# A change to a kernel

A Trainium2 kernel in Tile. Each change is traced through the code before it is run; then its result is given, and at the end why.

## The inputs

From the reference program:

~~~python
kernel_name = 'mk_gnn_preln_d1_gnn_r8_ca77dd'
_drawn_inputs = setup_inputs
def setup_inputs(seed: int=0):
    np.random.seed(seed)
    _w = jnp.asarray
    def _rec_inputs():
        import jax
        import jax.numpy as jnp
        _gk = jax.random.key(seed)
        x = -0.000202 + 1 * jax.random.normal(jax.random.fold_in(_gk, 1), (6250, 128), jnp.float32)
        src = jax.random.randint(jax.random.fold_in(_gk, 2), (200000,), 0, 6250, jnp.int32)
        dst = jnp.minimum((6250 * jax.random.uniform(jax.random.fold_in(_gk, 3), (200000,)) ** 2.0).astype(jnp.int32), 49999)
        _o = jnp.argsort(dst, stable=True)
        src = src[_o]
        dst = dst[_o]
        edge_attr_20 = jax.random.uniform(jax.random.fold_in(_gk, 11), (200000, 20), jnp.float32, 0.0, 1)
        edge_weight1 = jax.random.uniform(jax.random.fold_in(_gk, 13), (200000, 1), jnp.float32, 0.0, 1)
        return (x, src, dst, edge_attr_20, edge_weight1)
    x, src, dst, edge_attr_20, edge_weight1 = _rec_inputs()
    def _L0_gnn_setup():
        import jax, jax.numpy as jnp
        import numpy as np
        N_ATOMS = 6250
        N_PAIRS = 200000
        F = 128
        NF = 128
        RBF = 20
        LOG2 = float(np.log(2.0))
        def shifted_softplus(x):
            return jax.nn.softplus(x) - LOG2
        key = jax.random.key(seed)
        ks = jax.random.split(key, 12)
        inv = lambda n: 1.0 / np.sqrt(n)
        return {'atomic_embedding': jax.random.normal(ks[0], (N_ATOMS, F), jnp.float32), 'pair_indices': jax.random.randint(ks[1], (2, N_PAIRS), 0, N_ATOMS, jnp.int32), 'f_ij': jax.random.uniform(ks[2], (N_PAIRS, RBF), jnp.float32), 'f_ij_cutoff': jax.random.uniform(ks[3], (N_PAIRS, 1), jnp.float32), 'W_in': jax.random.normal(ks[4], (F, NF), jnp.float32) * inv(F), 'W_f1': jax.random.normal(ks[5], (RBF, NF), jnp.float32) * inv(RBF), 'b_f1': jnp.zeros((NF,), jnp.float32), 'W_f2': jax.random.normal(ks[6], (NF, NF), jnp.float32) * inv(NF), 'b_f2': jnp.zeros((NF,), jnp.float32), 'W_o1': jax.random.normal(ks[7], (NF, F), jnp.float32) * inv(NF), 'b_o1': jnp.zeros((F,), jnp.float32), 'W_o2': jax.random.normal(ks[8], (F, F), jnp.float32) * inv(F), 'b_o2': jnp.zeros((F,), jnp.float32)}
    _L0_gnn_all = _L0_gnn_setup()
    _L0_gnn_in = {k: v for k, v in _L0_gnn_all.items() if k in ('W_in', 'W_f1', 'b_f1', 'W_f2', 'b_f2', 'W_o1', 'b_o1', 'W_o2', 'b_o2')}
    del _L0_gnn_all
    return {'x': x, 'src': src, 'dst': dst, 'edge_attr_20': edge_attr_20, 'edge_weight1': edge_weight1, 'L0_gnn_W_in': _L0_gnn_in['W_in'], 'L0_gnn_W_f1': _L0_gnn_in['W_f1'], 'L0_gnn_b_f1': _L0_gnn_in['b_f1'], 'L0_gnn_W_f2': _L0_gnn_in['W_f2'], 'L0_gnn_b_f2': _L0_gnn_in['b_f2'], 'L0_gnn_W_o1': _L0_gnn_in['W_o1'], 'L0_gnn_b_o1': _L0_gnn_in['b_o1'], 'L0_gnn_W_o2': _L0_gnn_in['W_o2'], 'L0_gnn_b_o2': _L0_gnn_in['b_o2']}
def setup_inputs(seed=0):
    import zlib
    import numpy as np
    out = dict(_drawn_inputs(seed))
    spreads = {'L0_gnn_b_f1': (0.0, 0.1),
     'L0_gnn_b_f2': (0.0, 0.1),
     'L0_gnn_b_o1': (0.0, 0.1),
     'L0_gnn_b_o2': (0.0, 0.1)}
    factors = {}
    for name, (base, spread) in spreads.items():
        noise = np.random.default_rng([zlib.crc32(name.encode()), seed]).standard_normal(out[name].shape)
        drawn = base * np.exp(spread * noise) if base else spread * noise
        out[name] = jnp.asarray(drawn.astype(out[name].dtype))
    for name, factor in factors.items():
        out[name] = (out[name] * factor).astype(out[name].dtype)
    return out
~~~

## The kernel

This version passes the check below. Parts that the changes do not touch are left out, as marked.

~~~python
from contextlib import ExitStack
import concourse.bass as bass
import concourse.tile as tile
from concourse import mybir
from concourse._compat import with_exitstack
F32 = mybir.dt.float32
BF16 = mybir.dt.bfloat16
I32 = mybir.dt.int32
I16 = mybir.dt.int16
F16 = mybir.dt.float16
AF = mybir.ActivationFunctionType
ALU = mybir.AluOpType
AX = mybir.AxisListType
PSUM = bass.MemoryType.PSUM
DRAM = bass.MemoryType.DRAM
SP = mybir.EngineType.SP
EPS = 1e-5
P = 128
SC = 1024
SEG = 512
GRP = 16
CAP = 32
# ... lines 23 to 37 stand in the diff
    "over_pe": (1, "PE1"), "over_out": (1, "PE1"), "over_idx": (5, "DM"), "over_dg": (6, "L"), "over_row": (6, "PE2"),
    "over_eq": (1, "D0"), "over_sum": (8, "PE2"), "over_copy": (1, "A0"), "over_ji": (2, "DM"), "over_int": (3, "AX"),
    "so0": (-4, "D2"), "so1": (-2, "D2"), "so2": (-1, "DR"), "evac": (1, "DM"), "unit": (0, "PE2"), "rk_group": (-6, "DR"),
    "rk_local": (-2, "D2"), "rk_count": (-5, "PE2"), "rk_own": (-4, "D0"), "rk_over": (-2, "PE2"), "rk_slot": (-1, "D1"),
    "stat": (-1, "DR"), "rs0": (0, "AX"), "norm": (0, "D2"), "tp": (1, "PE2"), "relu": (2, "AE"), "mm": (2, "PE1"),
    "x1": (3, "L"), "rm": (3, "D0"), "x2": (3, "A2"), "x3": (4, "DR"), "fmax": (-4, "D2"), "f1": (0, "A1"),
    "f2": (0, "D2"), "f3": (1, "A2"), "f4": (1, "D2"), "l_eq": (1, "DM"), "l_count": (2, "PE2"), "l_dup": (1, "D0"),
    "l_scan": (1, "D1"), "l_before": (1, "PE2"), "l_index": (1, "D0"), "l_id": (2, "DR"), "l_place": (4, "PE2"),
    "l_take": (1, "D0"), "l_dg": (0, "AE"), "l_same": (1, "D0"), "l_sum": (1, "PE2"), "l_copy": (1, "L"),
    "l_ji": (1, "DM"), "l_int": (4, "L"),
}
UCLASS = 0
LSHIFT = 0
MAGIC = 12582912.0
BIG = 1024
SW = 16
LEARLY = 12
# ... lines 55 to 60 stand in the diff
PREP_GAP = 9
TAIL_AHEAD = 5
WIN = 21
WSEG = 256
HB = 64
NR = 3 * WIN
NACC = 4
FPARTS = ((0, 3), (3, 2), (5, 1))
CQ = 16
EARLY_N = 256
ZMAX = 60.0
HALF_AT = 64
@with_exitstack
def tile_gnn(ctx: ExitStack, tc: tile.TileContext, x, fB, cT, srcT, srcr, srci, dstr, win_, wf1, wf2, bias, bo1c, wo1,
             wo2, consts, ident, cmap, out, n_edges):
    nc = tc.nc
    N = out.shape[0]
    NP = x.shape[0]
    NB, RB, BE = fB.shape
    EP = NB * BE
    KF = 6 * RB
    K1 = KF + 3
    FE = RB * BE // P
    NSC = EP // SC
    HALF = NSC // 2
    spread = big(NSC)
    NCH = -(-n_edges // P)
    NQ = -(-NCH // 4)
    NPT = NP // P
    groups = node_groups(NP)
    tgroups = [(g * 512, min(4, (NP - g * 512) // P)) for g in range(-(-NP // 512))]
    NG = len(groups)
    caps = base_caps(NP, NSC)
    ACC_R = NP + P
    GN = NP // GRP
    ZR = 10 if ACC_R % 10 == 0 else 1
    ZEARLY = 3
    K1_END, K2_END, K3_END = 0, 16, 100
    Z2, Z3 = range(ZR), range(14, 14 + 3 * ZR, 3)
    mpq = sorted_quads(NQ)
    mpi = {q: n for n, q in enumerate(mpq)}
    ulist = unit_list(mpq)
    units = {u[0] for u in ulist}
    mbufs = [max(len(qs) + sum(q > qs[-1] and q + 4 <= i for q in mpq) for i, s, n, qs in ulist if s // 2 == j)
             for j in range(2)]
    splain = [q for q in range(NQ) if q not in mpi]
    plain = {q: n for n, q in enumerate(splain)}
    NS = len(splain)
    SR = -(-NS // 2)
    LB, LE = listed(NS) if spread else (0, 0)
    CE = min(128, EP // P) if spread else EP // P
    CB = min(4 * NS + 64, EP // P) if spread else 0
    lend = splain[LE - 1] if LE else 0
    scat = [0] * (NQ + 60)
    for q in splain:
        scat[q + (2 if LB <= plain[q] < LE else 4)] += min(4, NCH - 4 * q)
    NW = -(-(LE - LB) // SW)
    LR = P * NW
    ZL = ACC_R // ZR // P
    wsize = [min(SW, LE - LB - SW * w) for w in range(NW)]
    wend = [splain[LB + SW * w + wsize[w] - 1] for w in range(NW)]
    wlag = [LLAG] * (NW - 1) + [LASTLAG]
    for w in range(NW):
        scat[wend[w] + wlag[w] + 4] += 1
    for q in mpq[1::2] + mpq[-1:] * (len(mpq) % 2):
        scat[q + 10] += 1
    RET = max(120, sum(scat) - 64)
    ret_at = min(i for i in range(len(scat)) if sum(scat[:i + 1]) >= RET)
    cp = ctx.enter_context(tc.tile_pool(name="cp", bufs=1))
    dp = ctx.enter_context(tc.tile_pool(name="dp", bufs=1, space=DRAM))
    pg = ctx.enter_context(tc.tile_pool(name="pg", bufs=2))
    edge = ctx.enter_context(ExitStack())
    ld = edge.enter_context(tc.tile_pool(name="ld", bufs=3))
    wk = edge.enter_context(tc.tile_pool(name="wk", bufs=2))
    sp_ = edge.enter_context(tc.tile_pool(name="sp", bufs=4))
    ps = edge.enter_context(tc.tile_pool(name="ps", bufs=2, space=PSUM))
    accs = []
    for k in range(NACC):
        a_ = dp.tile([ACC_R + LR, P], F32, name=f"acc{k}")
        accs.append(a_)
    tab = dp.tile([NP * 3, P], BF16, name="tab")
# ... lines 142 to 162 left out
    accT = cp.tile([P, NP], F32, name="accT")
    zero = cp.tile([P, ACC_R // ZR], F32, name="zero")
    wgtb = cp.tile([P, 1], BF16, name="wgtb")
    iotw = cp.tile([P, GN // 2 + SLOTS], F16, name="iot")
    iot = iotw[:, GN // 2:]
# ... lines 168 to 246 left out
        hps = ps.tile([P, 4, P], F32, tag="B", name="hps", bufs=4)
# ... lines 248 to 257 left out
        xps = ps.tile([P, 4, P], F32, tag="B", name="xps", bufs=4)
# ... lines 259 to 284 left out
        del pst[g]
    def fb_load(b):
        t_ = ld.tile([P, FE], F32, tag="fb", name="fb", bufs=2)
        nc.sync.dma_start(t_, fB[b].rearrange("r e -> (r e)").rearrange("(p e) -> p e", p=P))
        fst[b] = {"f": t_}
    def fb_1(b):
        f3 = wk.tile([P, 3, FE], BF16, tag="f3", name="f3", bufs=2)
        nc.scalar.copy(f3[:, 0], fst[b]["f"])
        fst[b]["f3"] = f3
    def fb_max(b):
        nc.vector.tensor_reduce(fmax[:, b:b + 1], fst[b]["f"] if b in fst else late["fb"], axis=AX.X, op=ALU.max, apply_absolute_value=True)
    def fb_2(b):
        fr = wk.tile([P, FE], F32, tag="fr", name="fr", bufs=1)
        nc.vector.tensor_tensor(fr, fst[b]["f"], fst[b]["f3"][:, 0], op=ALU.subtract)
        fst[b]["fr"] = fr
    def fb_3(b):
        nc.scalar.copy(fst[b]["f3"][:, 1], fst[b]["fr"])
    def fb_4(b):
        f3 = fst[b]["f3"]
        nc.vector.tensor_tensor(f3[:, 2], fst[b]["fr"], f3[:, 1], op=ALU.subtract)
        nc.sync.dma_start(fsd[b].rearrange("g (p e) -> p g e", p=P), f3)
        late["fb"] = fst.pop(b)["f"]
    def seg_of(s):
        return SEG if spread and s < HALF else WSEG
    def load_sc(s):
        pp, hh, nh = s % HALF, s // HALF, min(SC, NQ * SEG - s * SC) // SEG
        top = caps[s]
        u = s % 2
        if u == 0:
            late["rb"] = ld.tile([P, 2, SEG], BF16, tag="rb", name="rb", bufs=2)
        rb, ft = late["rb"], fts[s // 2 % len(fts)]
        if s < 2 or u == 0:
            c = 1 if s < 2 else 2
            n = min(c * SC, NQ * SEG - s * SC)
            b, o = s * SC // BE, s * SC % BE
            for g, m in FPARTS:
                nc.sync.dma_start(ft[g * RB:(g + m) * RB, u * SC:u * SC + n],
                                  fsd[b, :m].rearrange("g (r e) -> (g r) e", r=RB)[:, o:o + n])
            for j in range(2):
                nc.sync.dma_start(rb[j * HB:(j + 1) * HB, u:u + c], reld[s:s + c, j * SEG:(j + 1) * SEG].unsqueeze(0)
                                  .to_broadcast([HB, c, SEG]))
        wn = ld.tile([P, 2, P], BF16, tag="wn", name="wn")
        m = SEG // seg_of(s)
        _, regs = nc.values_load_multi_w_load_instructions(
            base_3[pp:pp + 1, hh, 0:m * nh], engines=[SP], min_val=0, max_val=3 * top,
            skip_runtime_bounds_check_because="three times a place clamped on the chip to [0, top]")
        for k in range(m * nh):
            j, c = divmod(k, m)
            nc.sync.dma_start(wn[j * HB:j * HB + NR, c, :], tab[bass.ds(regs[k], NR), :])
        loads[s] = (ft[:, u * SC:(u + 1) * SC], rb[:, u], wn)
    def s1_pe(q):
        ft = loads[q // 2][0]
        j = q % 2
        z = ps.tile([P, 512], F32, tag="A", name="z", bufs=4)
        nc.tensor.matmul(z, ws, ft[:K1, j * SEG:(j + 1) * SEG], start=True, stop=True)
        st.setdefault(q, {})["z"] = z
    def s1_exp(q):
        a = wk.tile([P, 512], F32, tag="e", name="a", bufs=3)
        nc.scalar.activation(a, st[q]["z"], AF.Exp)
        st[q]["a"] = a
    def s1_ln(q):
        a = st[q]["a"]
        nc.scalar.activation(a, a, AF.Ln, bias=half, scale=0.5)
    def s1_oh(q):
        if q % 2 == 0:
            rb = loads[q // 2][1]
            oh = wk.tile([P, 512], BF16, tag="oh", name="oh")
            v = slice(0, min(2, NQ - q) * HB)
            nc.vector.tensor_scalar(oh[v], rb[v], rowid[v], None, op0=ALU.is_equal)
            late["oh"] = oh
        st[q]["oh"] = late["oh"]
    sbs = {}
    def sb_load(k):
        n = min(2, NS - 2 * k) * SEG
        t_ = ld.tile([P, 2 * SEG], I16, tag="sb", name="sb", bufs=4)
        nc.sync.dma_start(t_[:, :n], src16[k:k + 1, :n].to_broadcast([P, n]))
        sbs[k] = t_
    def plainq(q):
        return q not in mpi and not LB <= plain[q] < LE
    def s1_eq(q):
# ... lines 365 to 372 stand in the diff
        for b in range(2):
            nc.vector.tensor_tensor(eq[:, 2 * b:2 * b + 2],
                                    v[:, 2 * b * P:2 * (b + 1) * P].rearrange("p (i t) -> p t i", t=2),
                                    srcT_sb[:, n * 4 + 2 * b:n * 4 + 2 * b + 2].unsqueeze(2).to_broadcast([P, 2, P]),
                                    op=ALU.is_equal)
        st[q]["eq"] = eq
    lst = {}
    def l_base(w):
        return ACC_R + P * (NW - 1 - w)
    def l_eq(k):
        n = 2 * k
        eq = wk.tile([P, 4, P, 2], BF16, tag="eql", name="eql", bufs=2)
        nc.vector.tensor_tensor(eq, sbs.pop(k).rearrange("p (b i t) -> p b i t", b=4, t=2),
                                srcT_sb[:, n * 4:n * 4 + 8].rearrange("p (b t) -> p b t", t=2).unsqueeze(2)
                                .to_broadcast([P, 4, P, 2]), op=ALU.is_equal)
        lst["eq", k] = eq
    def l_count(g):
        t = ps.tile([P, 512], F32, tag="B", name="lcnt", bufs=4)
        for k in range(2):
            eq = lst.pop(("eq", 2 * g + k))
            for c in range(8):
                nc.tensor.matmul(t[:, 8 * k + c:8 * k + c + 1], eq[:, c // 2, :, c % 2], wgtb, start=True, stop=True)
        lst["cnt", g] = t
    def l_dup(w, g):
        if g == 0:
            lst["dup", w] = sp_.tile([P, 4 * SW], F32, tag="ldup", name="ldup", bufs=2)
        gg = (LB + SW * w) // 4 + g
        nc.vector.tensor_scalar(lst["dup", w][:, 16 * g:16 * g + 16], lst.pop(("cnt", gg))[:, :16], wgt2, None,
                                op0=ALU.is_ge)
    def l_scan(w):
        n = 4 * wsize[w]
        dup = lst["dup", w][:, :n]
        j = sp_.tile([P, 4 * SW], F32, tag="lj", name="lj", bufs=1)[:, :n]
        nc.vector.tensor_tensor_scan(j, dup, dup, 0.0, op0=ALU.add, op1=ALU.max)
        jd = sp_.tile([P, 4 * SW], BF16, tag="ljd", name="ljd", bufs=1)[:, :n]
        nc.vector.tensor_tensor(jd, j, dup, op=ALU.mult)
        tot = sp_.tile([P, 1], BF16, tag="ltot", name="ltot", bufs=1)
        nc.vector.tensor_copy(tot, j[:, n - 1:])
        lst["j", w], lst["jd", w], lst["tot", w] = j, jd, tot
    def l_before(w):
        t = ps.tile([P, 512], F32, tag="B", name="lpre", bufs=4)
        nc.tensor.matmul(t[:, 0:1], tri, lst.pop(("tot", w)), start=True, stop=True)
        lst["pre", w] = t
    def l_index(w):
        n0 = 4 * (LB + SW * w)
        n = 4 * wsize[w]
        dup, j, pre = lst.pop(("dup", w))[:, :n], lst.pop(("j", w)), lst.pop(("pre", w))[:, 0:1]
        row = sp_.tile([P, 4 * SW], F32, tag="lrow", name="lrow", bufs=1)[:, :n]
        nc.vector.tensor_scalar(row, j, pre, None, op0=ALU.add)
        oh = sp_.tile([P, P + LCAP + 1], BF16, tag="loh", name="loh", bufs=1)
        nc.vector.tensor_scalar(oh[:, :P + LCAP], iotl, pre, None, op0=ALU.is_equal)
        bad = sp_.tile([P, 4 * SW], F32, tag="lbad", name="lbad", bufs=1)[:, :n]
        nc.vector.tensor_scalar(bad, row, float(P), None, op0=ALU.is_gt)
        nc.vector.scalar_tensor_tensor(bad, j, float(LCAP), bad, op0=ALU.is_gt, op1=ALU.max)
        nc.vector.tensor_scalar(row, row, float(l_base(w) - 1), None, op0=ALU.add)
        nc.vector.scalar_tensor_tensor(j, row, trash, bad, op0=ALU.subtract, op1=ALU.mult)
        nc.vector.tensor_tensor(row, row, j, op=ALU.subtract)
        nc.vector.tensor_tensor(row, row, dup, op=ALU.mult)
        ji = sp_.tile([P, 4 * SW], I32, tag="lji", name="lji", bufs=2)[:, :n]
        nc.vector.tensor_tensor(ji, row, srcT_sb[:, n0:n0 + n], op=ALU.max)
        nc.vector.tensor_tensor(dropT[:, n0:n0 + n], bad, dup, op=ALU.mult)
        lst["ji", w], lst["oh", w] = ji, oh
    def l_id(w):
        n0 = 4 * (LB + SW * w)
        jd = lst.pop(("jd", w))
        own = sp_.tile([P, LCAP], F32, tag="lown", name="lown", bufs=1)
        n = 4 * wsize[w]
        t = wk.tile([P, 4 * SW], BF16, tag="lsel", name="lsel", bufs=1)[:, :n]
        for k in range(LCAP):
            nc.vector.scalar_tensor_tensor(t, jd, float(k + 1), srcT_sb[:, n0:n0 + n], op0=ALU.is_equal,
                                           op1=ALU.mult, accum_out=own[:, k:k + 1])
        two = sp_.tile([P, LCAP, 2], BF16, tag="ltwo", name="ltwo", bufs=1)
        nc.vector.tensor_copy(two[:, :, 0], own)
        nc.vector.tensor_tensor(two[:, :, 1], own, two[:, :, 0], op=ALU.subtract)
        lst["two", w] = two
    def l_place(w):
        t = ps.tile([P, 512], F32, tag="B", name="lid", bufs=4)
        oh, two = lst.pop(("oh", w)), lst.pop(("two", w))
        for k in range(LCAP):
            o = LCAP - 1 - k
# ... lines 453 to 468 left out
    def l_same(j):
        eq = wk.tile([P, P], F32, tag="leq", name="leq", bufs=1)
        nc.vector.tensor_scalar(eq, mp["L", j].pop("row")[:, :P], idl[:, j:j + 1], None, op0=ALU.is_equal)
        mp["L", j]["eq"] = eq
    def l_sum(j):
        t = ps.tile([P, 512], F32, tag="B", name="lsum", bufs=4)
        for k in range(NACC):
            nc.tensor.matmul(t[:, :P], mp["L", j]["eq"], lst["m", j][:, k], start=(k == 0), stop=(k == NACC - 1))
        nc.tensor.matmul(t[:, P:P + 1], mp["L", j]["eq"], wgt, start=True, stop=True)
# ... lines 478 to 512 left out
    def s2_m(q):
        if q in mpi:
# ... lines 515 to 521 left out
    def s3_pe(q):
# ... lines 523 to 526 left out
        for h in range(2):
            pp = ps.tile([P, 2, 256], F32, tag="B", name="pp", bufs=4)
            for c in range(2):
                k = 2 * h + c
                nc.tensor.matmul(pp[:, c, :129], st[q]["eq"][:, k, :], m[:, k, :129], start=True, stop=True)
# ... lines 532 to 578 left out
    def rank_group(r):
        qs = mpq[RKQ * r:RKQ * r + RKQ]
        nc4 = 4 * len(qs)
        srcf = wk.tile([P, 4 * RKQ], F32, tag="srcf", name="srcf", bufs=1)
        o = 4 * (NS + RKQ * r)
        nc.vector.tensor_scalar(srcf[:, :nc4], srcT_sb[:, o:o + nc4], float(GN // 2), None, op0=ALU.subtract)
        srcf = srcf[:, :nc4]
        cnt = wk.tile([P, 4 * RKQ], F32, tag="cnt", name="cnt", bufs=1)[:, :nc4]
        nc.vector.tensor_scalar(cnt, srcf, 1.0 / GN, 0.5 / GN, op0=ALU.mult, op1=ALU.add)
# ... lines 588 to 592 left out
        rk[r] = {"G": G[:, :nc4], "n": nc4, "qs": qs, "srcf": srcf, "cnt": cnt}
    def rank_local(r):
        nc4 = rk[r]["n"]
        ext = exts[r % 2]
        nc.vector.scalar_tensor_tensor(ext[:, :nc4, 1], rk[r]["cnt"], float(-GN), rk[r]["srcf"], op0=ALU.mult,
# ... lines 598 to 617 left out
        t = ps.tile([P, 512], F32, tag="B", name="rkp", bufs=4)
# ... lines 619 to 623 left out
        nc.vector.tensor_reduce(rank, rk[r]["ps"][:, :n * GRP].rearrange("p (x g) -> p x g", g=GRP), axis=AX.X,
                                op=ALU.max)
# ... lines 626 to 629 left out
        t = ps.tile([P, 512], F32, tag="B", name="rko", bufs=4)
# ... lines 631 to 649 left out
    def perm_oh(q):
        r, j = divmod(mpi[q], RKQ)
# ... lines 652 to 667 left out
    def part_ext(q):
        r, j = divmod(mpi[q], RKQ)
# ... lines 670 to 672 left out
        t = ps.tile([P, 512], F32, tag="B", name="pq", bufs=4)
# ... lines 674 to 677 left out
    def perm_out(q, k):
        h, s = divmod(k, 2)
        if s == 0:
            mp[q]["sg", h] = wk.tile([P, 2, MW], BF16, tag="eq", name="sg", bufs=3)
# ... lines 682 to 689 left out
    def over_pe(q):
        qs = mpq[mpi[q] // 2 * 2:mpi[q] + 1]
        t = ps.tile([P, 512], F32, tag="B", name="po", bufs=4)
        for p in qs:
            for c in range(4):
                nc.tensor.matmul(t[:, :PW], mp[p]["pm"][:, c, GRP * BCAP:], high(mp[p]["pt"][:, c:c + 1, :PW])[:, 0],
                                 start=(p == qs[0] and c == 0), stop=(p == q and c == 3))
        mp[q]["po"] = t
    def over_out(q):
        nc.scalar.copy(mos[mpi[q] // 2 % 2][:, :PW], mp[q].pop("po")[:, :PW])
    def over_idx(q):
        mo = mos[mpi[q] // 2 % 2]
        so = sp_.tile([P, 1], F32, tag="ovs", name="ovs", bufs=5)
        nc.vector.scalar_tensor_tensor(so, mo[:, PW - 1:PW], float(GN), mo[:, PW - 2:PW - 1], op0=ALU.mult, op1=ALU.add)
# ... lines 704 to 708 left out
    def over_row(q):
        t = ps.tile([P, 512], F32, tag="B", name="orow", bufs=4)
        if q in mpi:
            mo = mos[mpi[q] // 2 % 2]
# ... lines 713 to 718 left out
    def over_eq(q):
        eq = wk.tile([P, P], BF16, tag="oeq", name="oeq", bufs=1)
        nc.vector.tensor_scalar(eq, mp[q].pop("row")[:, :P], mp[q]["so"], None, op0=ALU.is_equal)
        mp[q]["eq"] = eq
    def over_sum(q):
        t = ps.tile([P, 512], F32, tag="B", name="osum", bufs=4)
        mo = mos[mpi[q] // 2 % 2]
        nc.tensor.matmul(t[:, :P + 4], mp[q]["eq"], mo[:, 2 * P:], start=True, stop=False)
        nc.tensor.matmul(t[:, :P], mp[q]["eq"], mo[:, P:2 * P], start=False, stop=False)
        nc.tensor.matmul(t[:, :P], mp[q]["eq"], mo[:, :P], start=False, stop=True)
# ... lines 729 to 742 left out
    def unit_oh(s, qs, h):
        for q in qs[h * len(qs) // 3:(h + 1) * len(qs) // 3]:
            so = wk.tile([P, GN], BF16, tag="so", name="so", bufs=RND + 2)
            w = mp[q]["ms", s // 2][:, s % 2].bitcast(F32)
            nc.vector.tensor_scalar(so, iotw[:, :GN], w[:, 3 * P // 2:3 * P // 2 + 1], None, op0=ALU.is_equal)
            mp[q]["oh", s] = so
    un = {}
    def unit_pe(s, qs, half):
# ... lines 751 to 753 left out
                t = ps.tile([P, 512], F32, tag="B", name="un", bufs=4)
                un[s].append(t)
        ts = un[s]
        n = (len(qs) + 1) // 2
        for q in qs[n:] if half else qs[:n]:
            for k in range(3):
                for g in range(4):
                    v = slice(g * CAP, (g + 1) * CAP)
                    nc.tensor.matmul(ts[g][:, :GN], mp[q]["ms", s // 2][v, s % 2, k * P:(k + 1) * P], mp[q]["oh", s][v],
                                     start=(q == qs[0] and k == 0), stop=(q == qs[-1] and k == 2))
    def unit(s, qs, i):
        unit_pe(s, qs, 0)
        if first <= i < NQ:
            s2_pe_x(i)
        unit_pe(s, qs, 1)
    def unit_evac(s, n):
        for g, t in enumerate(un.pop(s)):
            o = (8 * (s % 2) + 4 * (s // 2) + g) * GN
            v = accT[:, o:o + GN]
            if n == 0:
                nc.vector.tensor_copy(v, t[:, :GN])
            else:
                nc.vector.tensor_tensor(v, t[:, :GN], v, op=ALU.add)
    def s3_scatter(q):
        if q in mpi:
# ... lines 779 to 782 left out
        else:
            w, k = divmod(plain[q] - LB, SW)
# ... lines 785 to 813 left out
    with tc.manual_schedule():
        nc.scalar.preload_act_table_set("natural_log_exp_and_others")
        nc.gpsimd.memset(zero, 0.0)
        nc.gpsimd.iota(iotw, pattern=[[1, GN // 2 + SLOTS]], base=-(GN // 2), channel_multiplier=0, allow_small_or_imprecise_dtypes=True)
# ... lines 818 to 907 left out
        iotl = cp.tile([P, P + LCAP], F16, name="iotl")
        def consts_late():
            nc.vector.memset(dropT, 0.0)
            for ext_ in exts:
                nc.vector.memset(ext_, 0.0)
            nc.vector.tensor_scalar(tri, iot[:, :P], lane, None, op0=ALU.is_gt)
            nc.vector.tensor_scalar(trib, iot[:, :P], lane, float(BIG), op0=ALU.is_equal, op1=ALU.mult)
            nc.vector.tensor_tensor(trib, trib, tri, op=ALU.add)
            nc.vector.tensor_scalar(iotp, iot, float(BIG), None, op0=ALU.add)
        def consts_later():
            nc.vector.tensor_reduce(fmax[:, 0:1], fb0, axis=AX.X, op=ALU.max, apply_absolute_value=True)
            nc.vector.memset(onesf, 1.0)
            nc.vector.tensor_copy(wgtb, wgt)
            nc.vector.tensor_scalar(unit2[:, 0], iot[:, :P], lane, None, op0=ALU.is_equal)
            nc.vector.tensor_scalar(unit2[:, 1], iot[:, :P], lane, float(GN), op0=ALU.is_equal, op1=ALU.mult)
            for mo_ in mos:
                nc.vector.tensor_copy(mo_[:, PW:PW + 1], wgt)
            nc.vector.tensor_scalar(iotl, iotw[:, GN // 2:GN // 2 + P + LCAP], float(LCAP - 1), None, op0=ALU.subtract)
        sb_load(0)
        if NQ > 2:
            load_sc(1)
            gate = cp.tile([1, 1], BF16, name="gate")
            nc.gpsimd.tensor_copy(gate, loads[1][2][0:1, 0, 0:1])
        for j in range(ZR):
            zero_piece(nc.gpsimd, 1, j)
        if NB > 1:
            fb_load(1)
        hooks = {}
        def at(i, point, fn, *a):
            hooks.setdefault((i, point), []).append((fn, a))
        def put(name, base, fn, *a, busy=()):
            d, point = AT[name]
            i = max(clear(base + d, busy) if busy else base + d, 0)
            at(i, point, fn, *a)
            return i
        def run(i, point):
            for fn, a in hooks.pop((i, point), []):
                fn(*a)
        at(6 if spread else 0, "D2", rel_ext, 0, rel0)
        at(5 if spread else 0, "D2", consts_later)
        if CE < EP // P:
            w = (CE + 4 * NS) // 2
            for i, a, b in ((8, CE, w), (10, w, 4 * NS), (13, CB, EP // P)):
                at(i, "L", src_cols, a, b)
                at(i + 4, "D2", src_narrow, a, b, nc.vector)
        for b in range(1, -(-NQ // CQ)):
            at(CQ * b - CQ // 2, "L", c_load, b)
        def half_load(k):
            t_ = wk.tile([HALF, SEG], I32, tag="lm", name="half", bufs=2)
            nc.sync.dma_start(t_, dstr[HALF:2 * HALF, k * SEG:(k + 1) * SEG])
            idx[1, k * SEG] = t_
        def half_piece(k):
            lo, hi = k * SEG, (k + 1) * SEG
            rel_ext(1 + k, rel(1, lo, hi, "x3", bufs=1))
        for k in range(2):
            at(HALF_AT + 8 * k if spread else 0, "L", half_load, k)
            at(HALF_AT + 8 * k + 3 if spread else 0, "D2", half_piece, k)
        for j in range(ZR):
            at(Z2[j] if spread else 0, "L", zero_piece, nc.sync, 2, j)
        for j in range(ZR):
            at(Z3[j] if spread else 0, "L", zero_piece, nc.sync, 3, j)
        for g in range(1, NG):
            if not spread:
                xt_load(g)
                for fn in (prep_stat, prep_rs0, prep_norm, prep_tp, prep_relu, prep_mm, prep_x1, prep_rm, prep_x2,
                           prep_x3):
                    fn(g)
                continue
            t0 = prep_start(g)
            at(t0 - 3, "L", xt_load, g)
            put("stat", t0, prep_stat, g)
            put("rs0", t0, prep_rs0, g)
            put("norm", t0, prep_norm, g)
            put("tp", t0, prep_tp, g)
            put("relu", t0, prep_relu, g)
            put("mm", t0, prep_mm, g)
            put("x1", t0, prep_x1, g)
            put("rm", t0, prep_rm, g)
            put("x2", t0, prep_x2, g)
            put("x3", t0, prep_x3, g)
# ... lines 988 to 996 stand in the diff
            else:
                at(7, "D2", fb_max, b)
            put("f1", t0, fb_1, b)
            put("f2", t0, fb_2, b)
            put("f3", t0, fb_3, b)
            put("f4", t0, fb_4, b)
        busy = units | {prep_start(g) + k for g in range(1, NG) for k in range(5)}
        mid = clear(NQ // 2, busy, 2) - 6 if spread else 0
        def late_loads():
            nc.sync.dma_start(bo2b, bias[1:2, :].to_broadcast([P, P]))
            nc.sync.dma_start(bo1_sb, bo1c)
            nc.sync.dma_start(wo1_sb, wo1)
            nc.sync.dma_start(wo2_sb, wo2)
        def late_bias():
            nc.vector.tensor_scalar(nbo1, bo1_sb, -1.0, None, op0=ALU.mult)
            bb = wk.tile([P, 1, P], F32, tag="rm", name="bb", bufs=1)
            nc.vector.tensor_copy(bb[:, 0], bo1_sb.to_broadcast([P, P]))
            bps = ps.tile([P, 4, P], F32, tag="B", name="bps", bufs=4)
            nc.tensor.matmul(bps[:, 0], bb[:, 0], wo2_sb, start=True, stop=True)
            late["bps"] = bps
        def late_add():
            nc.vector.tensor_tensor(bo2b, bo2b, late["bps"][:, 0], op=ALU.add)
        def bound_abs():
            t_ = wk.tile([K1, P], F32, tag="h", name="wabs", bufs=1)
            nc.scalar.activation(t_, w1f, AF.Abs)
            v_ = wk.tile([K1, P], F32, tag="rm", name="wsel", bufs=1)
            nc.vector.tensor_copy(v_, con[:K1, 15:16].to_broadcast([K1, P]))
            late["wabs"] = t_, v_
        def bound_sum():
            t_ = ps.tile([P, 512], F32, tag="B", name="gps", bufs=4)
            nc.tensor.matmul(t_[:, :P], late["wabs"][1], late["wabs"][0], start=True, stop=True)
            late["gps"] = t_
        def bound_max():
            nc.vector.tensor_reduce(zcol[:, 0:1], late["gps"][:, :P], axis=AX.X, op=ALU.max)
        def large_own():
            nc.vector.tensor_reduce(zcol[:, 1:2], fmax, axis=AX.X, op=ALU.max)
            nc.vector.scalar_tensor_tensor(zcol[:, 1:2], zcol[:, 1:2], 1.0, zcol[:, 0:1], op0=ALU.max, op1=ALU.mult)
            nc.vector.tensor_scalar(zcol[:, 2:3], zcol[:, 1:2], ZMAX, None, op0=ALU.is_gt)
        def large_any():
            t_ = ps.tile([P, 512], F32, tag="B", name="lps", bufs=4)
            nc.tensor.matmul(t_[:, 0:1], onesf, zcol[:, 2:3], start=True, stop=True)
            late["lps"] = t_
        def large_all():
            nc.vector.tensor_scalar(zcol[:, 3:4], late["lps"][:, 0:1], 0.0, None, op0=ALU.is_gt)
        def r0_load(g):
            o, T = tgroups[g]
            t_ = ld.tile([P, 4, P], F32, tag="fb", name="r0t", bufs=2)
            nc.sync.dma_start(wide(t_[:, :T], T), rows(accs[0], o, T))
            pst["r", g] = t_
        def r0_tp(g):
            T = tgroups[g][1]
            tp = ps.tile([P, 4, P], F32, tag="B", name="rtp", bufs=4)
            for t in range(T):
                nc.tensor.transpose(tp[:, t, :], pst["r", g][:, t, :], idt)
            pst["p", g] = tp
        def r0_add(g):
            o, T = tgroups[g]
            v = nodes(accT, o, T)
            nc.vector.tensor_tensor(v, tiles(pst["p", g], T), v, op=ALU.add)
        def x_load(k):
            tag, n = (("pt", 3), ("pt", 3), ("pm", 2), ("pm", 2))[k]
            t_ = pg.tile([P, MW, 4] if tag == "pt" else [P, 4, 2 * P], F32, tag=tag, name="xl", bufs=3 if tag == "pt" else 2)
            v = t_.rearrange("p a b -> p (a b)")
            g0 = sum((3, 3, 2, 2)[:k])
            for g in range(g0, min(g0 + n, len(tgroups))):
                o, T = tgroups[g]
                xl[g] = v[:, (g - g0) * 512:(g - g0 + 1) * 512].rearrange("p (t f) -> p t f", f=P)
                nc.sync.dma_start(wide(xl[g][:, :T], T), rows(x, o, T))
        def x_last(g):
            o, T = tgroups[g]
            xl[g] = fts[(g - 10) // 2].bitcast(F32)[:, (g - 10) % 2 * 4 * P:((g - 10) % 2 + 1) * 4 * P].rearrange("p (t f) -> p t f", f=P)
            nc.sync.dma_start(wide(xl[g][:, :T], T), rows(x, o, T))
        def x_bias(g):
            T = tgroups[g][1]
            v = xl[g][:, :T]
            nc.vector.tensor_tensor(v, v, bo2b.unsqueeze(1).to_broadcast([P, T, P]), op=ALU.add)
        if spread:
            k = clear(mid + 9, busy, 2)
            at(k - 1, "D2", bound_abs)
            at(k, "PE2", bound_sum)
# ... lines 1077 to 1097 left out
        for g in range(len(tgroups)):
            i = clear(max(r0_at + 1, ret_at + 12), units)
# ... lines 1100 to 1103 left out
        for r in range(1 if min(2, NQ) and spread else 0, -(-len(mpq) // RKQ)):
# ... lines 1105 to 1109 left out
            k = put("rk_count", i, rank_count, r, busy=units)
            k = max(k + 1, i + AT["rk_own"][0])
            at(k, AT["rk_own"][1], rank_own, r)
            k = clear(max(k, i + AT["rk_over"][0]), units)
# ... lines 1114 to 1117 left out
        for k in range(1, -(-NS // 2)):
            if not LB <= 2 * k < LE:
                at(max(0, splain[2 * k] - 4), "L", sb_load, k)
        for w in range(NW):
            for g in range(wsize[w] // 4):
                n = LB + SW * (w - 1) + 4 * g - LSHIFT
                i = splain[n] + 2 if w else 7 + 3 * g
                while w and (i not in mpi or i in units):
                    i -= 1
                for k in range(2):
                    kk = (LB + SW * w + 4 * g) // 2 + k
                    at(max(0, i + k - 2), "L", sb_load, kk)
                    put("l_eq", i + k, l_eq, kk)
                i = put("l_count", i, l_count, (LB + SW * w) // 4 + g, busy=units)
                k = put("l_dup", i, l_dup, w, g)
            i = put("l_scan", i, l_scan, w)
            i = put("l_before", i - 1, l_before, w, busy=units)
            put("l_index", i, l_index, w)
            assert i + 1 <= splain[LB + SW * w] + 1
            put("l_id", i, l_id, w)
            i = put("l_place", i, l_place, w, busy=units)
            put("l_take", i, l_take, w)
            i = clear(max(wend[w] + wlag[w], ulist[-1][0] + 1 if w == NW - 1 else 0), units)
# ... lines 1141 to 1144 left out
            k = clear(i + AT["l_sum"][0], units)
# ... lines 1146 to 1154 left out
        for q in mpq:
# ... lines 1156 to 1159 left out
            if q + 4 in units:
# ... lines 1161 to 1172 left out
            if mpi[q] % 2 or q == mpq[-1]:
                k = mpq[mpi[q] + 1] if mpi[q] + 1 < len(mpq) else q + 3
# ... lines 1175 to 1178 left out
                k = put("over_row", q, over_row, q, busy=units)
                put("over_eq", k, over_eq, q)
                k = put("over_sum", q, over_sum, q, busy=units)
# ... lines 1182 to 1186 left out
        for k, (i, s, n, qs) in enumerate(ulist):
            for h in range(3):
                d, point = AT[f"so{h}"]
                at(max(i + d, ulist[k - 1][0] if k else 0), point, unit_oh, s, qs, h)
            put("unit", i, unit, s, qs, i)
# ... lines 1192 to 1229 left out
        for i in range(max(NQ + 7, last + 22, r0_end + 2, lend + 24)):
# ... lines 1231 to 1240 left out
            if first <= i - 1 < NQ and i - 1 not in units:
# ... lines 1242 to 1281 left out
            if first <= i - 2 < NQ and i - 2 not in mpi and not plainq(i - 2):
# ... lines 1283 to 1302 left out
    with tc.For_i(0, redo, 1):
        anew = nc.values_load(flagi[:, 1:2], min_val=0, max_val=1, skip_runtime_bounds_check_because="0 or 1")
        with tc.For_i(0, anew, 1):
            nc.vector.memset(accT, 0.0)
# ... lines 1307 to 1311 left out
        with tc.For_i(0, trips, 1) as ci:
# ... lines 1313 to 1363 left out
            eq = wk.tile([P, P], F32, tag="eq", name="feq", bufs=3)
            nc.vector.tensor_tensor(eq, sb, scol.to_broadcast([P, P]), op=ALU.is_equal)
            pp = ps.tile([P, 132], F32, tag="B", name="fpp", bufs=4)
            nc.tensor.matmul(pp[:, :129], eq, m[:, :129], start=True, stop=True)
# ... lines 1368 to 1380 left out
    with tc.manual_schedule():
# ... lines 1382 to 1391 left out
            nc.gpsimd.tensor_tensor(a2[:, :T], a2[:, :T], tl[g][3][:, :T], op=ALU.add)
        def t_sum2(g):
            T = tgroups[g][1]
            a1 = tl[g][1]
            eng = nc.vector if g % 2 else nc.gpsimd
            eng.tensor_tensor(a1[:, :T], a1[:, :T], tl[g][2][:, :T], op=ALU.add)
        def t_tp(g):
            tp = pt.tile([P, 4, P], F32, tag="tp", name="tp")
            for t in range(tgroups[g][1]):
                nc.tensor.transpose(tp[:, t, :], tl[g][1][:, t, :], idt)
            tl[g]["tp"] = tp
        def t_cp(g):
            o, T = tgroups[g]
            oT = tk.tile([P, 4, P], F32, tag="oT", name="oT")
            nc.vector.tensor_tensor(tiles(oT, T), tiles(tl[g]["tp"], T), nodes(accT, o, T), op=ALU.add)
            tl[g]["oT"] = oT.rearrange("p t f -> p (t f)")
        def t_z(g):
            w = tgroups[g][1] * P
            z = pt.tile([P, 512], F32, tag="z", name="tz", bufs=4)
            nc.tensor.matmul(z[:, :w], wo1_sb, tl[g]["oT"][:, :w], start=True, stop=True)
            tl[g]["z"] = z
        def t_ln(g):
            w = tgroups[g][1] * P
            z = tl[g]["z"]
            e = tk.tile([P, 512], F32, tag="e", name="te")
            nc.scalar.activation(e[:, :w], z[:, :w], AF.Abs, bias=bo1_sb)
            nc.scalar.activation(e[:, :w], e[:, :w], AF.Exp, scale=-1.0)
            l = tk.tile([P, 512], F32, tag="l", name="tl")
            nc.scalar.activation(l[:, :w], e[:, :w], AF.Ln, bias=half, scale=0.5)
            tl[g]["l"] = l
        def t_act(g):
            w = tgroups[g][1] * P
            a = tk.tile([P, 512], F32, tag="a", name="ta")
            nc.vector.scalar_tensor_tensor(a[:, :w], tl[g]["z"][:, :w], nbo1, tl[g]["l"][:, :w], op0=ALU.max,
                                           op1=ALU.add)
            tl[g]["act"] = a
        def t_y(g):
            y = pt.tile([P, 4, P], F32, tag="y", name="ty")
            for t in range(tgroups[g][1]):
                nc.tensor.matmul(y[:, t, :], tl[g]["act"][:, t * P:(t + 1) * P], wo2_sb, start=True, stop=True)
            tl[g]["y"] = y
        def t_out(g):
            o, T = tgroups[g]
            w = T * P
            y = tk.tile([P, 4, P], F32, tag="yo", name="yo")
            nc.vector.tensor_tensor(y[:, :T], tl[g]["y"][:, :T], xl[g][:, :T], op=ALU.add)
            if N - o >= w:
                nc.sync.dma_start(rows(out, o, T), wide(y[:, :T], T))
            else:
                n = min(T, 2)
                for h in range(T // n):
                    b = o + h * n * P
                    full, rest = divmod(min(max(N - b, 0), n * P), n)
                    if full:
                        nc.sync.dma_start(out[b:b + full * n, :].rearrange("(p t) f -> p t f", t=n),
                                          y[:full, h * n:(h + 1) * n])
                    if rest:
                        nc.sync.dma_start(out[b + full * n:b + full * n + rest, :].rearrange("(p t) f -> p t f", p=1),
                                          y[full:full + 1, h * n:h * n + rest])
            del tl[g]
        for g in range(min(TAIL_AHEAD, TG)):
            for k in (1, 2, 3):
                t_load(g, k)
        for j in range(-1, TG + 4):
            if TAIL_AHEAD <= j + TAIL_AHEAD < TG:
                for k in (1, 2, 3):
                    t_load(j + TAIL_AHEAD, k)
            if j + 1 < TG:
                t_sum1(j + 1)
                t_sum2(j + 1)
            if 0 <= j < TG:
                t_tp(j)
            if 0 <= j - 1 < TG:
                t_cp(j - 1)
                t_z(j - 1)
            if 0 <= j - 3 < TG:
                t_act(j - 3)
                t_y(j - 3)
            if 0 <= j - 1 < TG:
                t_ln(j - 1)
# ... lines 1472 to 1478 stand in the diff
    return qs
def unit_rounds(qs, a):
    out = [qs[:a]] if a else []
    n = max(1, (len(qs) - a + RND - 1 - RLAST) // RND)
    return out + [qs[a + RND * r:a + RND * (r + 1)] for r in range(n - 1)] + [qs[a + RND * (n - 1):]]
UCLASSES = (lambda i, g: i in g and i - 3 not in g, lambda i, g: i in g, lambda i, g: i not in g,
            lambda i, g: True, lambda i, g: i not in g and i - 3 not in g)
def unit_list(qs):
    end = qs[-1]
    grouped = set(qs)
    todo = []
    for j in range(2):
        rounds = unit_rounds(qs, UOFF * j)
        for n, m in enumerate(rounds):
            if m:
                last = n == len(rounds) - 1
                step = 2 if last else min(RND // 2, (rounds[n + 1][-1] - m[-1]) / 2)
                a = m[-1] + ULAG
                todo += [(max(a + int(k * step), UFIRST[2 * j + k]), last, 2 * j + k, n, m) for k in range(2)]
    out, used = [], set()
    for a, last, s, n, m in sorted(todo, key=lambda t: (t[0], t[2])):
        while a in used or a - 1 in used or (not last and a <= end and not UCLASSES[UCLASS](a, grouped)):
            a += 1
        used.add(a)
        out.append((a, s, n, m))
    return sorted(out, key=lambda t: t[0])
def listed(ns):
    return LEARLY, ns // 4 * 4
def unit_its(qs):
    return {u[0] for u in unit_list(qs)} if qs else set()
def clear(i, busy, n=1):
    while any(i + k in busy for k in range(n)):
        i += 1
    return i
def node_groups(n):
    first = min(EARLY_N, n)
    return [(0, first // P)] + [(o, min(2, (n - o) // P)) for o in range(first, n, 256)]
def big(n_sc):
    return n_sc >= 64
def prep_start(g):
    busy = unit_its(sorted_quads(4 * PREP_GAP * (g + 8)))
    return clear(7 + PREP_GAP * (g - 1), busy, 2) - 1
def base_caps(n, n_sc):
    groups = node_groups(n)
    caps = []
    for s in range(n_sc):
        ready = n
        if big(n_sc) or s < 2:
            for g in range(1, len(groups)):
                if prep_start(g) + 3 >= 2 * s - 4:
                    ready = groups[g][0]
                    break
        caps.append(ready - WIN)
    return caps
def _layout(inputs):
    import numpy as np
    p = "L0_gnn_"
    x = np.asarray(inputs["x"])
    src, dst = np.asarray(inputs["src"]), np.asarray(inputs["dst"])
    f, c = np.asarray(inputs["edge_attr_20"]), np.asarray(inputs["edge_weight1"])
    n, e = x.shape[0], src.shape[0]
    rb = f.shape[1]
    be = 4 * SC
    np_ = -(-n // P) * P
    ep = -(-e // be) * be
    pad = ep - e
    xp = np.pad(x, ((0, np_ - n), (0, 0)))
    fp = np.pad(f, ((0, pad), (0, 0)))
    srcp = np.concatenate([src, (np.arange(pad) * (n // P) % n).astype(src.dtype)])
    dstp = np.pad(dst, (0, pad), mode="edge")
    n_sc = ep // SC
    caps = np.array(base_caps(np_, n_sc), np.float32)
    lane = np.arange(P)
    con = np.zeros((P, 16), np.float32)
    con[:, 0] = lane % HB // 3
    con[:, 1] = np.power(3.0, 63.0 - lane)
    con[:, 2] = 2.0 * con[:, 1]
    con[:, 3] = np_ + lane
    con[:, 4] = 0.5
    con[:, 13] = lane
# ... lines 1559 to 1562 left out
    nq = -(-nch // 4)
    mq = sorted_quads(nq)
    order = [q for q in range(nq) if q not in mq] + mq + list(range(nq, ep // P // 4))
# ... lines 1566 to 1577 left out
    return {
# ... lines 1579 to 1583 left out
        "srci": srcp.reshape(-1, 2, P).transpose(0, 2, 1).reshape(-1, SEG)[order].reshape(-1, SC),
# ... lines 1585 to 1612 left out
~~~

## The check

Each version is built for the chip and then run in the instruction-level simulator with its race detector on. The run must end, and the outputs must be finite and agree with the reference within bounds. A version can fail by a data race, a semaphore race, a deadlock, NaN or inf, wrong values, a read of memory that it has not written, or a refusal by the build. The simulator fills memory that was never written with NaN and refuses most reads of bytes that still belong to an earlier tile. Tile gives a tile its slot at its first write; tiles of one tag take their slots in the order in which the code first writes them, while other ready work may be reordered; a deadlock over slots is found when the kernel is built.

## Change 1, to the kernel above

~~~diff
--- before.py
+++ after.py
@@ -23,15 +23,16 @@
 BCAP = 16
 OVC = 128
 SLOTS = GRP * BCAP + OVC
-MP0 = 2
-MPGAPS = (2,) * 21 + (1, 2, 2)
+MPEARLY = (2, 4, 5, 7, 8, 10, 11, 13, 14)
+MP0 = 16
+MPGAPS = (2,)
 MPEND = 1
 RND = 8
 RLAST = 2
 RKQ = 8
 ULAG = 7
 UOFF = RND // 2
-UFIRST = (24, 24, 22, 26)
+UFIRST = (18, 18, 16, 22)
 AT = {
     "pm": (1, "D2"), "rem1": (2, "DM"), "rem2": (2, "DR"), "ext": (2, "AX"), "p0": (3, "PE2"), "p1": (3, "PE2"),
     "p2": (4, "PE1"), "p3": (4, "PE1"), "o0": (4, "A0"), "o1": (4, "A0"), "o2": (5, "L"), "o3": (5, "A0"), "rg0": (4, "A1"), "rg1": (5, "A1"),
@@ -55,6 +56,7 @@
 LLAG = 12
 LASTLAG = 5
 LCAP = 7
+EQ_AT = (4, 0, 12, 8)
 LZERO = (9, 11, 13, 41)
 PW = 387
 MW = 388
@@ -365,8 +367,9 @@
         if not plainq(q):
             return
         n = plain[q]
-        if n < min(LB, NP // SEG):
-            eq = accT[:, n * SEG:(n + 1) * SEG].rearrange("p (c f) -> p c f", c=4)
+        if n < min(LB, 10):
+            o = EQ_AT[n // 3] * GN + n % 3 * SEG
+            eq = accT[:, o:o + SEG].rearrange("p (c f) -> p c f", c=4)
         else:
             eq = wk.tile([P, 4, P], F32, tag="eq", name="eq", bufs=3)
         v = sbs[n // 2][:, n % 2 * SEG:(n % 2 + 1) * SEG]
@@ -988,9 +991,8 @@
         for b in range(1, NB):
             t0 = 2
             if b > 1:
-                t0 = 8 * b - 8
-                while t0 + 1 not in mpi or t0 + 1 in units:
-                    t0 -= 1
+                t0 = next(t for t in sorted(range(8 * b - 16, 8 * b - 6), key=lambda t: (abs(t - 8 * b + 8), t))
+                          if t + 1 in mpi and t + 1 not in units)
                 at(max(6, t0 - 6), "L", fb_load, b)
             if b > 1:
                 at(max(8, t0 + AT["fmax"][0]), AT["fmax"][1], fb_max, b)
@@ -1472,7 +1474,7 @@
             if 0 <= j - 4 < TG:
                 t_out(j - 4)
 def sorted_quads(nq):
-    qs, q = [], MP0
+    qs, q = [e for e in MPEARLY if e < nq - MPEND], MP0
     while q < nq - MPEND:
         qs.append(q)
         q += MPGAPS[(len(qs) - 1) % len(MPGAPS)]
~~~

### Trace

1. The hunks in order.
 - Constants: a new `MPEARLY`, `MP0 = 16`, `MPGAPS = (2,)` and lower `UFIRST`. These move grouped quads, unit iterations and hooks.
 - `EQ_AT = (4, 0, 12, 8)` is new.
 - `s1_eq`: the one-hot for the first plain quads goes to other columns of `accT`, and n = 10, 11 go to tag `eq`.
 - The `t0` search for splitting `fB[b]` may now land later than `8 * b - 8`.
 - `sorted_quads` starts from the early list.

2. Sizes. NP = 6272, GN = 392, EP = 200704, NB = 49, NSC = 196, NCH = 1563, NQ = 391. The new list is 2,4,5,7,8,10,11,13,14,16,18,...,388, which is 9 + 187 = 196 quads. NS = 195, against 193 before (198 grouped). LB = 12, LE = 192, NW = 12. The plain quads are 0,1,3,6,9,12,15,17,19,21,23,25,27,...

3. Units. For j=1 the first round is [2,4,5,7], so starts are max(14,16) = 16 and max(18,22) = 22. Class 0 wants i grouped and i-3 not grouped: 16 fails on 13, 17 is not grouped, and 18 holds. For j=0 the round is [2..13], giving 20 and 24. So s=2 is at 18, s=0 at 20, s=3 at 22 and s=1 at 24. Later units are 28, 32, 36, ... With `evac` at +1, `accT` is first written at 19, 21, 23 and 25.

4. Do the one-hots in `accT` collide with these? n=0..2 sit at 4*392 = 1568 and end at 3104, below 3136 (s=2, evac 19); their quads are 0, 1, 3. n=3..5 sit at 0..1536 (s=0, evac 21), quads 6, 9, 12. n=6..8 sit at 4704..6240, inside 6272 (s=3, evac 23), last quad 19. n=9 sits at 3136 (s=1, evac 25), quad 21. The exact iteration of `s3_pe` is left out. A lag of two or three iterations stays ahead, and the same tile gives Tile its dependencies.

5. Is n=10, 11 in tag `eq` (bufs 3) a hang? The shape is [P,4,P] F32, as in the existing branch that n=192 took. `sg` is shared two per grouped quad. A reader follows within a few iterations, so at most the fourth allocation waits for an older reader. No cycle shows.

6. Tag `sb`, bufs 4. Plain loads are now at 0 (k=1), 5 (k=2), 11 (k=3), 15 (k=4) and 19 (k=5). Listed loads are at 5,6,8,9,11,12,14,15. At 9 the live tiles are k=2,7,8,9, which is four. At 11, k=10 needs the tile of k=8, freed by `l_eq` in iteration 11. The old schedule had such a wait at 8 (k=2,6,7,3 live, then k=8), so this closes with free slots taken from the pool.

7. Feature splits. For b=2 t0 is 7, for b=3 it is 15, and for b=4 it is 25, because 24 is a unit. From then on t0 = 8b-7 and `fb_4` is at 8b-6. `base_caps` places superchunk s near iteration 2s-4, so s=4b loads near 8b-4. The write comes first.

8. Listing. For w=0, `l_count` moves to 19, `l_before` to 21 and `l_index` to 22; the assertion asks 22 <= 28. For w>=1 it asks at most 32w+23 <= 32w+28. Both hold.

9. Rank group 1 now has quads 14,16,...,28. It reads source columns 812..843, and CB = 844 covers them early. `mbufs` peaks at 12 for both halves (s=1 at 24 holds 8+4), so no large space growth follows.

10. Overflow pairs use `mos[mpi[q] // 2 % 2]`, two persistent tiles, so program order alone decides which pair's data a reader sees. Pairs end at 4, 7, 10, 13, 16, 20, ... The writer `over_out` has offset (1, "PE1"). The printed base is `k = mpq[mpi[q] + 1]`, with the put lines left out; base q would ask for `pt` at q+1, before `ext` at q+2, so base k is taken. The last reader is `put("over_sum", q, over_sum, q, busy=units)`, offset (8, "PE2").

11. Old steady state: pair q, two pairs later q+8, next quad q+10, so `over_out` is at q+11 and `over_sum` at q+8 or q+9. At the old gap of 1, two pairs are still 7 apart, so the writer is at q+9 or later against q+8, or later than a shifted read.

12. New early state. For q=4, `over_sum` is at 12 (no unit). The pair two later ends at 10 and its k is 11, so `over_out(10)` is at 12, point PE1, into `mos[0]`. For q=7 the read is at 15; the pair ending at 13 has k=14 and writes at 15. For q=10 the read is at 18, a unit, so it moves to 19; the pair ending at 16 has k=18 and writes at 19. All three tie, with the writer at PE1 and the reader at PE2.

13. Does PE1 run before PE2 in an iteration? The loop that runs the points is left out. The names, and the chain `tp` (1, PE2), `relu` (2, AE), `mm` (2, PE1), `x1` (3, L), fit PE1 first. Then `over_out(10)` replaces columns 0..386 of `mos[0]` before `over_sum(4)` multiplies `mo[:, 2 * P:]`, `mo[:, P:2 * P]` and `mo[:, :P]`. The index `so` (q+5 = 9) and `eq` belong to the old pair, the messages to the new one. Tile orders both accesses, so there is no race, just another pair's finite data.

14. Is the content empty? The unit slots are 16 groups of CAP = 32 for 512 edges, a mean fill of 32 per group, so overflow is common. The affected messages would reach wrong nodes.

15. Weighing. Space, `accT` columns, splits, listing and `sb` slots close on printed lines or with margin. The two-tile reuse of `mos` does not: early pairs three iterations apart remove the distance the old gaps kept. The forecast is finite wrong sums, dependent on the unprinted base and point order.

Verdict before the run: it gives wrong values (chance of passing: 42 in 100).

### Result

The version passed the check.

## Why change 1 passed

A near version deadlocked:

~~~text
DeadlockException: Deadlock detected!
Tile fr_1482 (needed by I-1483, InstTensorTensor from kernel.py::300) is waiting for a slot of tag 'fr' (without tag= or offset=, a tile's tag is its name) of pool 'wk' (bufs=1); all of that tag's slots are held by fr_1480.
Tile pq_1556 (needed by I-1557, InstMatmult from kernel.py::678) is waiting for a slot of tag 'B' of pool 'ps' (bufs=4); all of that tag's slots are held by hps_1547, lcnt_1451, orow_1550, pq_1553.
If the tiles on a line above must be live at the same time, raise bufs= for their tag or give some of them another tag.
  line 1612, in kernel: with tile.TileContext(nc) as tc:
~~~

From that version to this one:

~~~diff
--- before.py
+++ after.py
@@ -992,7 +992,6 @@
             t0 = 2
             if b > 1:
-                t0 = 8 * b - 8
-                while t0 + 1 not in mpi or t0 + 1 in units:
-                    t0 -= 1
+                t0 = next(t for t in sorted(range(8 * b - 16, 8 * b - 6), key=lambda t: (abs(t - 8 * b + 8), t))
+                          if t + 1 in mpi and t + 1 not in units)
                 at(max(6, t0 - 6), "L", fb_load, b)
             if b > 1:
~~~

The tightest place is tag `fr` with `bufs=1`: `fb_2` writes it at offset 0, and `fb_4`, its last reader, comes at offset 1. Two blocks given the same `t0` would put the second `fb_2` before the first `fb_4`.

The changed grouped list and `UFIRST` give units at 18, 20, 22, 24, 28. The near version's search only goes down. For b=3 it starts at 16 and stops at 15. For b=4 it starts at 24, meets the units 24, 22, 20 and 18 and the ungrouped 25, 23, 21, 19 and 17, and also stops at 15. That matches the message: `fr_1482` waits, in an `InstTensorTensor`, for the one slot held by `fr_1480`. On the Vector queue, `fb_4` of block 3 stands behind that write. The line about `pq_1556` and tag `B` is likely a consequence; the message does not state the link.

The passing search takes the nearest legal value on either side. For b=4 it rejects 24 and 23 and takes 25, since 26 is grouped and not a unit. The blocks then start at 7, 15, 25, 33, so each `fb_4` precedes the next `fb_2`.

The deciding rule, from the message and code, is that a one-slot tile must be released before the next first write in schedule order.

On a chip. No chip run of this version is shown, and a pass in the simulator leaves that open.

The trace in hindsight. Step 7 computed 7, 15 and 25 correctly, but tested only whether `fsd` is written before its load. It never asked whether two blocks share an iteration while `name="fr", bufs=1` is live, nor ran the replaced `t0 -= 1` loop, which would have shown 15 twice.

The forecast came from steps 10 to 14. Step 10 chose the base of `over_out` although its `put` is unprinted. Step 13 took PE1 before PE2 from the names and from the chain `tp`, `relu`, `mm`, `x1`, which puts its PE2 point and its PE1 point in different iterations and so does not order the two within one. The overwrite at 12 rests on both. The pass shows no value beyond the bounds, so the predicted failure did not happen; whether either premise fails is not shown.

Step 14's count stands: `v = slice(g * CAP, (g + 1) * CAP)` gives each of the 16 groups 32 rows for a quad of 512 edges, so a mean fill of about 32 makes overflow common. Its conclusion that messages reach wrong nodes rests on the unproved overwrite of steps 10 to 13. Step 15 listed splits as closed without a slot check.

To carry over. When a change alters the busy set that a schedule search avoids, run the search for neighbouring blocks and check that their start iterations stay far enough apart for the one-buffer tags they share.
